# Moving the preparation of the two-part fc1 weights from the first tile's late-weight block to the second tile, on its own semaphore, with the late-weight counts renumbered

A Trainium2 kernel in raw Bass, reviewed for correctness before it was run.

## The reference

~~~python
import numpy as np
import jax
import jax.numpy as jnp
def _softmax(x, axis=-1):
    return jax.nn.softmax(x, axis=axis)
def _gelu(x):
    return jax.nn.gelu(x, approximate=True)
def _silu(x):
    return jax.nn.silu(x)
def _sigmoid(x):
    return jax.nn.sigmoid(x)
def _layernorm(x, axis=-1, eps=1e-05):
    m = jnp.mean(x, axis=axis, keepdims=True)
    v = jnp.var(x, axis=axis, keepdims=True)
    return (x - m) / jnp.sqrt(v + eps)
def _scatter_add(tgt, idx, src, axis=0):
    return tgt.at[idx].add(src)
def _segment_sum(src, seg, n):
    return jax.ops.segment_sum(src, seg, n)
kernel_name = 'mk_conv_seq_d1_conv_nchw256_r4_8aa79f'
def setup_inputs(seed: int=0):
    np.random.seed(seed)
    _w = jnp.asarray
    def _rec_inputs():
        import jax
        import jax.numpy as jnp
        _gk = jax.random.key(seed)
        x = -0.0003929 + 0.9999 * jax.random.normal(jax.random.fold_in(_gk, 1), (16, 64, 16, 16), jnp.float32)
        return x
    x = _rec_inputs()
    def _L0_conv_setup():
        import jax, jax.numpy as jnp
        import numpy as np
        C = 64
        HEADS = 8
        WIN = 8
        SHIFT = 4
        HIDDEN = int(C * 4.0)
        EPS = 1e-06
        def _ln2d(x, g, b):
            mu = jnp.mean(x, axis=1, keepdims=True)
            var = jnp.mean(jnp.square(x - mu), axis=1, keepdims=True)
            xh = (x - mu) * jax.lax.rsqrt(var + EPS)
            return xh * g[None, :, None, None] + b[None, :, None, None]
        def _window_partition(x, win):
            b, c, h, w = x.shape
            x = x.reshape(b, c, h // win, win, w // win, win)
            x = jnp.transpose(x, (0, 2, 4, 3, 5, 1))
            return x.reshape(-1, win * win, c)
        def _window_reverse(windows, win, h, w, b):
            c = windows.shape[-1]
            x = windows.reshape(b, h // win, w // win, win, win, c)
            x = jnp.transpose(x, (0, 5, 1, 3, 2, 4))
            return x.reshape(b, c, h, w)
        def _mha(x, in_w, in_b, out_w, out_b):
            nw, L, c = x.shape
            dh = c // HEADS
            qkv = x @ in_w.T + in_b
            q, k, v = jnp.split(qkv, 3, axis=-1)
            reshape_h = lambda t: t.reshape(nw, L, HEADS, dh).transpose(0, 2, 1, 3)
            q, k, v = (reshape_h(q), reshape_h(k), reshape_h(v))
            scores = jnp.einsum('nhid,nhjd->nhij', q, k) / jnp.sqrt(jnp.float32(dh)).astype(x.dtype)
            attn = jax.nn.softmax(scores, axis=-1)
            out = jnp.einsum('nhij,nhjd->nhid', attn, v)
            out = out.transpose(0, 2, 1, 3).reshape(nw, L, c)
            return out @ out_w.T + out_b
        key = jax.random.key(seed)
        ks = jax.random.split(key, 16)
        s = lambda fan: 1.0 / np.sqrt(fan)
        return {'x': jax.random.normal(ks[0], (16, C, 16, 16), jnp.float32), 'norm1_g': jnp.ones((C,), jnp.float32), 'norm1_b': jnp.zeros((C,), jnp.float32), 'in_w': jax.random.normal(ks[1], (3 * C, C), jnp.float32) * s(C), 'in_b': jnp.zeros((3 * C,), jnp.float32), 'out_w': jax.random.normal(ks[2], (C, C), jnp.float32) * s(C), 'out_b': jnp.zeros((C,), jnp.float32), 'proj_w': jax.random.normal(ks[3], (C, C), jnp.float32) * s(C), 'proj_b': jnp.zeros((C,), jnp.float32), 'norm2_g': jnp.ones((C,), jnp.float32), 'norm2_b': jnp.zeros((C,), jnp.float32), 'fc1_w': jax.random.normal(ks[4], (HIDDEN, C), jnp.float32) * s(C), 'fc1_b': jnp.zeros((HIDDEN,), jnp.float32), 'fc2_w': jax.random.normal(ks[5], (C, HIDDEN), jnp.float32) * s(HIDDEN), 'fc2_b': jnp.zeros((C,), jnp.float32)}
    _L0_conv_all = _L0_conv_setup()
    _L0_conv_in = {k: v for k, v in _L0_conv_all.items() if k in ('norm1_g', 'norm1_b', 'in_w', 'in_b', 'out_w', 'out_b', 'proj_w', 'proj_b', 'norm2_g', 'norm2_b', 'fc1_w', 'fc1_b', 'fc2_w', 'fc2_b')}
    del _L0_conv_all
    return {'x': x, 'L0_conv_norm1_g': _L0_conv_in['norm1_g'], 'L0_conv_norm1_b': _L0_conv_in['norm1_b'], 'L0_conv_in_w': _L0_conv_in['in_w'], 'L0_conv_in_b': _L0_conv_in['in_b'], 'L0_conv_out_w': _L0_conv_in['out_w'], 'L0_conv_out_b': _L0_conv_in['out_b'], 'L0_conv_proj_w': _L0_conv_in['proj_w'], 'L0_conv_proj_b': _L0_conv_in['proj_b'], 'L0_conv_norm2_g': _L0_conv_in['norm2_g'], 'L0_conv_norm2_b': _L0_conv_in['norm2_b'], 'L0_conv_fc1_w': _L0_conv_in['fc1_w'], 'L0_conv_fc1_b': _L0_conv_in['fc1_b'], 'L0_conv_fc2_w': _L0_conv_in['fc2_w'], 'L0_conv_fc2_b': _L0_conv_in['fc2_b']}
def reference(x, L0_conv_norm1_g, L0_conv_norm1_b, L0_conv_in_w, L0_conv_in_b, L0_conv_out_w, L0_conv_out_b, L0_conv_proj_w, L0_conv_proj_b, L0_conv_norm2_g, L0_conv_norm2_b, L0_conv_fc1_w, L0_conv_fc1_b, L0_conv_fc2_w, L0_conv_fc2_b):
    import jax
    import jax.numpy as jnp
    def _L0_conv_ref(x, norm1_g, norm1_b, in_w, in_b, out_w, out_b, proj_w, proj_b, norm2_g, norm2_b, fc1_w, fc1_b, fc2_w, fc2_b):
        import jax, jax.numpy as jnp
        import numpy as np
        C = 64
        HEADS = 8
        WIN = 8
        SHIFT = 4
        HIDDEN = int(C * 4.0)
        EPS = 1e-06
        def _ln2d(x, g, b):
            mu = jnp.mean(x, axis=1, keepdims=True)
            var = jnp.mean(jnp.square(x - mu), axis=1, keepdims=True)
            xh = (x - mu) * jax.lax.rsqrt(var + EPS)
            return xh * g[None, :, None, None] + b[None, :, None, None]
        def _window_partition(x, win):
            b, c, h, w = x.shape
            x = x.reshape(b, c, h // win, win, w // win, win)
            x = jnp.transpose(x, (0, 2, 4, 3, 5, 1))
            return x.reshape(-1, win * win, c)
        def _window_reverse(windows, win, h, w, b):
            c = windows.shape[-1]
            x = windows.reshape(b, h // win, w // win, win, win, c)
            x = jnp.transpose(x, (0, 5, 1, 3, 2, 4))
            return x.reshape(b, c, h, w)
        def _mha(x, in_w, in_b, out_w, out_b):
            nw, L, c = x.shape
            dh = c // HEADS
            qkv = x @ in_w.T + in_b
            q, k, v = jnp.split(qkv, 3, axis=-1)
            reshape_h = lambda t: t.reshape(nw, L, HEADS, dh).transpose(0, 2, 1, 3)
            q, k, v = (reshape_h(q), reshape_h(k), reshape_h(v))
            scores = jnp.einsum('nhid,nhjd->nhij', q, k) / jnp.sqrt(jnp.float32(dh)).astype(x.dtype)
            attn = jax.nn.softmax(scores, axis=-1)
            out = jnp.einsum('nhij,nhjd->nhid', attn, v)
            out = out.transpose(0, 2, 1, 3).reshape(nw, L, c)
            return out @ out_w.T + out_b
        shortcut = x
        xn = _ln2d(x, norm1_g, norm1_b)
        b, c, h, w = xn.shape
        win = min(WIN, h, w)
        pad_h = (win - h % win) % win
        pad_w = (win - w % win) % win
        if pad_h or pad_w:
            xn = jnp.pad(xn, ((0, 0), (0, 0), (0, pad_h), (0, pad_w)))
        hp, wp = (xn.shape[2], xn.shape[3])
        shifted = 0 < SHIFT < win
        if shifted:
            xn = jnp.roll(xn, shift=(-SHIFT, -SHIFT), axis=(2, 3))
        windows = _window_partition(xn, win)
        attn_out = _mha(windows, in_w, in_b, out_w, out_b)
        attn_out = attn_out @ proj_w.T + proj_b
        y = _window_reverse(attn_out, win, hp, wp, b)
        if shifted:
            y = jnp.roll(y, shift=(SHIFT, SHIFT), axis=(2, 3))
        if pad_h or pad_w:
            y = y[:, :, :h, :w]
        y = shortcut + y
        z = _ln2d(y, norm2_g, norm2_b)
        z = jnp.einsum('bchw,oc->bohw', z, fc1_w) + fc1_b[None, :, None, None]
        z = jax.nn.gelu(z, approximate=False)
        z = jnp.einsum('bchw,oc->bohw', z, fc2_w) + fc2_b[None, :, None, None]
        return y + z
    def _gn(v, G=32, eps=1e-05):
        B_, C_, H_, W_ = v.shape
        g = v.reshape(B_, G, C_ // G, H_, W_)
        m = jnp.mean(g, axis=(2, 3, 4), keepdims=True)
        s = jnp.var(g, axis=(2, 3, 4), keepdims=True)
        return ((g - m) / jnp.sqrt(s + eps)).reshape(v.shape)
    def _ln_c(v, eps=1e-06):
        m = jnp.mean(v, axis=1, keepdims=True)
        s = jnp.var(v, axis=1, keepdims=True)
        return (v - m) / jnp.sqrt(s + eps)
    def _ln_t(v, eps=1e-05):
        m = jnp.mean(v, axis=-1, keepdims=True)
        s = jnp.var(v, axis=-1, keepdims=True)
        return (v - m) / jnp.sqrt(s + eps)
    def _to_tokens(v):
        B_, C_, H_, W_ = v.shape
        return v.reshape(B_, C_, H_ * W_).transpose(0, 2, 1)
    def _from_tokens(t, like):
        B_, C_, H_, W_ = like.shape
        return t.transpose(0, 2, 1).reshape(B_, C_, H_, W_)
    x = _L0_conv_ref(x, L0_conv_norm1_g, L0_conv_norm1_b, L0_conv_in_w, L0_conv_in_b, L0_conv_out_w, L0_conv_out_b, L0_conv_proj_w, L0_conv_proj_b, L0_conv_norm2_g, L0_conv_norm2_b, L0_conv_fc1_w, L0_conv_fc1_b, L0_conv_fc2_w, L0_conv_fc2_b)
    return x
_drawn_inputs = setup_inputs
def setup_inputs(seed=0):
    import zlib
    import numpy as np
    out = dict(_drawn_inputs(seed))
    spreads = {'L0_conv_norm1_g': (1.0, 0.2),
     'L0_conv_norm1_b': (0.0, 0.1),
     'L0_conv_in_b': (0.0, 0.1),
     'L0_conv_out_b': (0.0, 0.1),
     'L0_conv_proj_b': (0.0, 0.1),
     'L0_conv_norm2_g': (1.0, 0.2),
     'L0_conv_norm2_b': (0.0, 0.1),
     'L0_conv_fc1_b': (0.0, 0.1),
     'L0_conv_fc2_b': (0.0, 0.1)}
    factors = {}
    for name, (base, spread) in spreads.items():
        noise = np.random.default_rng([zlib.crc32(name.encode()), seed]).standard_normal(out[name].shape)
        drawn = base * np.exp(spread * noise) if base else spread * noise
        out[name] = jnp.asarray(drawn.astype(out[name].dtype))
    for name, factor in factors.items():
        out[name] = (out[name] * factor).astype(out[name].dtype)
    return out
~~~

## The kernel before

This version passed the check below.

~~~python
from contextlib import ExitStack
import numpy as np
import concourse.bass as bass
from concourse import mybir
F32 = mybir.dt.float32
F32R = mybir.dt.float32r
ALU = mybir.AluOpType
ACT = mybir.ActivationFunctionType
AX = mybir.AxisListType
B, C, HH, WW = 16, 64, 16, 16
WIN, SHIFT = 8, 4
HEADS = 8
D = C // HEADS
HIDDEN = 4 * C
EPS = 1e-6
P = 128
TOK = HH * WW
TILES = B // 2
L = WIN * WIN
PAIRS = TOK // L
BLK = TOK // P
GRP = BLK * 2
M2 = HIDDEN // P
STEP = 2 * TOK
STEPS = TILES // 2
ALL = TILES * TOK
MASK_SPLIT = 5
NV = 12
G1, B1, BQ, BV, OUTB, PROJB, G2, B2, FC2B, FC1B = 0, 1, 2, 4, 5, 6, 7, 8, 9, 10
NM = 12
EARLY = P + NM + NV + 3 * C
LATE = HIDDEN + M2 * C + 3 * P
def swin_block_kernel(nc, x_tok_d, x_ch_d, early_d, late_d, out_d):
    ctx = ExitStack()
    with ctx:
        def sb(name, shape, dtype=F32):
            return ctx.enter_context(nc.sbuf_tensor(name, shape, dtype))
        def bank(name):
            return ctx.enter_context(nc.psum_tensor(name, [P, 512], F32))
        def sem(name):
            return ctx.enter_context(nc.semaphore(name))
        x_tok = sb("x_tok", [P, ALL])
        x_ch = sb("x_ch", [P, ALL])
        early = sb("early", [P, EARLY])
        late = sb("late", [P, LATE])
        ident = early[:, 0:P]
        half_mask = early[:, P:P + 2]
        head_mask = early[:, P + 2:P + 2 + HEADS]
        row_mask = early[:, P + 10:P + 12]
        vec = early[:, P + NM:P + NM + NV]
        w_in_t = early[:, P + NM + NV:EARLY]
        w_fc1_t = late[:, 0:HIDDEN]
        w_fc2_t = late[:, HIDDEN:HIDDEN + M2 * C]
        w_v_x = late[0:C, LATE - 3 * P:LATE - 2 * P]
        out_w_x = late[0:C, LATE - 2 * P:LATE - P]
        proj_w_t = late[0:C, LATE - P:LATE]
        w_qk = sb("w_qk", [P, 2, P])
        w_v = sb("w_v", [P, P])
        b_qk = sb("b_qk", [P, 3])
        b_v = sb("b_v", [P, 1])
        w_out = sb("w_out", [P, 2, C])
        b_out = sb("b_out", [P, 1])
        w_fc1 = sb("w_fc1", [P, HIDDEN])
        w_fc1_r = sb("w_fc1_r", [P, 2, HIDDEN], F32R)
        b_fc1 = sb("b_fc1", [P, M2])
        zeros = sb("zeros", [P, P])
        stats1 = sb("stats1", [P, 2, GRP, 6])
        mv1 = sb("mv1", [P, 2, GRP, 2])
        var1 = sb("var1", [P, 2, GRP])
        rstd1 = sb("rstd1", [P, 2, GRP])
        stats2 = sb("stats2", [P, 2, GRP, 6])
        mv2 = sb("mv2", [P, 2, GRP, 2])
        var2 = sb("var2", [P, 2, GRP])
        rstd2 = sb("rstd2", [P, 2, GRP])
        minus_half = sb("minus_half", [P, GRP])
        xhat = sb("xhat", [P, 2, TOK])
        zhat = sb("zhat", [P, 2, TOK])
        xn = sb("xn", [P, 2, TOK])
        q_bd = sb("q_bd", [P, 2, PAIRS, P])
        k_ch = sb("k_ch", [P, 2, TOK])
        k_mask = sb("k_mask", [P, 2, PAIRS, HEADS, L])
        v_z = sb("v_z", [P, 2, PAIRS, P])
        row_max = sb("row_max", [P, 2, HEADS], F32R)
        minus_ident = sb("minus_ident", [P, P], F32R)
        probs = sb("probs", [P, 2, 512])
        probs_t = sb("probs_t", [P, 2, 512])
        row_sum = sb("row_sum", [P, 2, PAIRS, HEADS])
        recip = sb("recip", [P, PAIRS * HEADS])
        recip_x = sb("recip_x", [P, PAIRS * HEADS, 2 * D])
        recip_t = sb("recip_t", [P, 512])
        attn = sb("attn", [P, PAIRS, 2, L])
        y_all = sb("y_all", [P, ALL])
        z_all = sb("z_all", [P, 2, ALL], F32R)
        hidden = sb("hidden", [P, 2, 4, STEP])
        result = sb("result", [P, 2, STEP])
        ps_s = [bank("ps_s0"), bank("ps_s1")]
        ps_pt = bank("ps_pt")
        ps_u = [bank("ps_u0"), bank("ps_u1")]
        ps_m0, ps_m1, ps_m2 = bank("ps_m0"), bank("ps_m1"), bank("ps_m2")
        ps_h = [ps_m0, ps_u[0], ps_s[0], ps_s[1]]
        ps_f = [ps_pt, ps_u[1]]
        s_early, s_late = sem("s_early"), sem("s_late")
        s_xtok, s_xch = [sem(f"s_xtok{i}") for i in range(4)], sem("s_xch")
        s_zeros = sem("s_zeros")
        s_ident, s_kmask0, s_centred1, s_centred2 = (
            sem("s_ident"), sem("s_kmask0"), sem("s_centred1"), sem("s_centred2"))
        s_zero, s_wqkv, s_bps, s_bias, s_lps, s_latew = (
            sem("s_zero"), sem("s_wqkv"), sem("s_bps"), sem("s_bias"), sem("s_lps"), sem("s_latew"))
        s_st1, s_mv1, s_var1, s_rstd1, s_xhat, s_x1, s_xn = (
            sem("s_st1"), sem("s_mv1"), sem("s_var1"), sem("s_rstd1"), sem("s_xhat"), sem("s_x1"), sem("s_xn"))
        s_qk, s_qkch, s_kmask, s_v, s_vz = (
            sem("s_qk"), sem("s_qkch"), sem("s_kmask"), sem("s_v"), sem("s_vz"))
        s_scores, s_max, s_shifted, s_exp, s_sum, s_pt, s_ptsb, s_pv = (
            sem("s_scores"), sem("s_max"), sem("s_shifted"), sem("s_exp"), sem("s_sum"), sem("s_pt"),
            sem("s_ptsb"), sem("s_pv"))
        s_recip, s_recx, s_r, s_rsb, s_attn, s_proj, s_y, s_yt = (
            sem("s_recip"), sem("s_recx"), sem("s_r"), sem("s_rsb"), sem("s_attn"), sem("s_proj"),
            sem("s_y"), sem("s_yt"))
        s_st2, s_mv2, s_var2, s_rstd2, s_zhat, s_zt, s_z, s_zlow = (
            sem("s_st2"), sem("s_mv2"), sem("s_var2"), sem("s_rstd2"), sem("s_zhat"), sem("s_zt"), sem("s_z"),
            sem("s_zlow"))
        s_fc1, s_gelu, s_fc2, s_res = sem("s_fc1"), sem("s_gelu"), sem("s_fc2"), sem("s_res")
        s_out = [sem(f"s_out{s}") for s in range(STEPS)]
        XTOK = [(0, 1), (1, 2), (2, 4), (4, 8)]
        def xtok_load(k):
            return next(i for i, (a, b) in enumerate(XTOK) if a <= k < b)
        def columns(s):
            n = 2 if s == STEPS - 1 else 1
            return [slice(i * STEP // n, (i + 1) * STEP // n) for i in range(n)]
        def out_bank(s, i):
            return ps_m2 if i else ps_f[s % 2]
        def tile_ok(k):
            return 0 <= k < TILES
        block = ctx.enter_context(nc.Block())
        @block.sync
        def _(sp):
            for i, (a, b) in enumerate(XTOK):
                if i == 2:
                    sp.dma_start(late[:], late_d).then_inc(s_late, 16)
                sp.dma_start(x_tok[:, a * TOK:b * TOK], x_tok_d[:, a * TOK:b * TOK]).then_inc(s_xtok[i], 16)
            sp.dma_start(x_ch[:], x_ch_d).then_inc(s_xch, 16)
            for s in range(STEPS):
                for i, c in enumerate(columns(s)):
                    sp.wait_ge(s_res, s + 1 + i)
                    sp.dma_start(out_d[:, s * STEP + c.start:s * STEP + c.stop],
                                 result[:, s % 2, c]).then_inc(s_out[s], 16)
            for s in range(STEPS):
                sp.wait_ge(s_out[s], 16 * len(columns(s)))
        @block.tensor
        def _(pe):
            def scores(k, b, p):
                if k == 0 and p % 2 == 0:
                    pe.wait_ge(s_kmask, p // 2 + 1)
                    pe.wait_ge(s_kmask0, p // 2 + 1)
                if k >= 1 and p == 0:
                    pe.wait_ge(s_kmask, k + 2)
                if p == 0:
                    pe.wait_ge(s_qkch, 3 * k + 3)
                if k * PAIRS + p >= 2:
                    pe.wait_ge(s_exp, k * PAIRS + p - 1)
                nc.tensor.matmul(ps_s[p % 2][:], q_bd[:, b, p, :],
                                 k_mask[:, b, p].rearrange("q h j -> q (h j)"),
                                 start=True, stop=True).then_inc(s_scores, 1)
            def shift_scores(k, b, p):
                if k * PAIRS + p == 0:
                    pe.wait_ge(s_ident, 1)
                pe.wait_ge(s_max, k * PAIRS + p + 1)
                nc.tensor.matmul(ps_s[p % 2][:], minus_ident[:],
                                 row_max[:, p % 2, :].unsqueeze(2).to_broadcast([P, HEADS, L]),
                                 start=False, stop=True, skip_group_check=True).then_inc(s_shifted, 1)
            def transpose_probs(k, b, p):
                pe.wait_ge(s_exp, k * PAIRS + p + 1)
                if k * PAIRS + p >= 1:
                    pe.wait_ge(s_ptsb, k * PAIRS + p)
                for hp in range(4):
                    ins = nc.tensor.transpose(ps_pt[:, hp * P:(hp + 1) * P],
                                              probs[:, p % 2, hp * P:(hp + 1) * P], ident)
                ins.then_inc(s_pt, 1)
            def weigh_values(k, b, p):
                pe.wait_ge(s_ptsb, k * PAIRS + p + 1)
                if p == 0:
                    pe.wait_ge(s_vz, 4 * k + 4)
                    if k >= 2:
                        pe.wait_ge(s_attn, k - 1)
                for hp in range(4):
                    ins = nc.tensor.matmul(ps_u[b][32 * hp:32 * hp + 32, p * P:(p + 1) * P],
                                           v_z[:, b, p, 32 * hp:32 * hp + 32],
                                           probs_t[:, p % 2, hp * P:(hp + 1) * P],
                                           start=True, stop=True, tile_position=(0, 32 * hp))
                ins.then_inc(s_pv, 1)
            def x_transpose(k, b):
                pe.wait_ge(s_xhat, k + 1)
                if k >= 1:
                    pe.wait_ge(s_vz, 4 * k)
                for n in range(BLK):
                    ins = nc.tensor.transpose(ps_m0[:, n * P:(n + 1) * P],
                                              xhat[:, b, n * P:(n + 1) * P], ident)
                ins.then_inc(s_x1, 1)
            def project_qk(k, b):
                pe.wait_ge(s_xn, k + 1)
                for i in range(2):
                    ins = nc.tensor.matmul(ps_m0[:, i * TOK:(i + 1) * TOK], w_qk[:, i, :], xn[:, b, :],
                                           start=True, stop=True)
                ins.then_inc(s_qk, 1)
            def project_v(k, b):
                pe.wait_ge(s_qkch, 3 * k + 3)
                for n in range(BLK):
                    ins = nc.tensor.matmul(ps_m0[:, n * P:(n + 1) * P], xn[:, b, n * P:(n + 1) * P], w_v[:],
                                           start=True, stop=True)
                ins.then_inc(s_v, 1)
            def recip_transpose(k, b):
                pe.wait_ge(s_recx, k + 1)
                if k >= 2:
                    pe.wait_ge(s_zlow, 2 * k - 2)
                for p in range(PAIRS):
                    ins = nc.tensor.transpose(
                        ps_m1[:, p * P:(p + 1) * P],
                        recip_x[:, p * HEADS:(p + 1) * HEADS, :].rearrange("q h e -> q (h e)"), ident)
                ins.then_inc(s_r, 1)
            def project_out(k, b):
                pe.wait_ge(s_attn, k + 1)
                if k == 0:
                    pe.wait_ge(s_latew, 3)
                if k >= 1:
                    pe.wait_ge(s_centred2, k)
                for w in range(2):
                    ins = nc.tensor.matmul(ps_m2[C * w:C * w + C, 0:TOK], w_out[:, w, :], attn[:, :, w, :],
                                           start=True, stop=True)
                ins.then_inc(s_proj, 1)
            def y_transpose(k, b):
                pe.wait_ge(s_y, k + 1)
                for n in range(BLK):
                    ins = nc.tensor.transpose(ps_m2[:, n * P:(n + 1) * P],
                                              y_all[:, k * TOK + n * P:k * TOK + (n + 1) * P], ident)
                ins.then_inc(s_yt, 1)
            def z_transpose(k, b):
                pe.wait_ge(s_zhat, k + 1)
                pe.wait_ge(s_rsb, k + 1 + tile_ok(k + 1))
                for n in range(BLK):
                    ins = nc.tensor.transpose(ps_m1[:, n * P:(n + 1) * P],
                                              zhat[:, b, n * P:(n + 1) * P], ident)
                ins.then_inc(s_zt, 1)
            def fc1(s, ns=range(4)):
                pe.wait_ge(s_zlow, 4 * s + 4)
                if s == 0:
                    pe.wait_ge(s_latew, 8)
                for n in ns:
                    w, m = n // M2, n % M2
                    if s >= 1:
                        pe.wait_ge(s_gelu, 4 * (s - 1) + n + 1)
                    for part in range(2):
                        ins = nc.tensor.matmul(ps_h[n][:], w_fc1_r[:, part, m * P:(m + 1) * P],
                                               z_all[:, w, s * STEP:(s + 1) * STEP],
                                               start=(part == 0), stop=(part == 1))
                    ins.then_inc(s_fc1, 1)
            def fc2(s):
                if s >= 2:
                    pe.wait_ge(s_res, s - 1)
                pe.wait_ge(s_gelu, 4 * s + 4)
                for i, c in enumerate(columns(s)):
                    for m in range(M2):
                        for w in range(2):
                            ins = nc.tensor.matmul(out_bank(s, i)[C * w:C * w + C, c], w_fc2_t[:, m * C:(m + 1) * C],
                                                   hidden[:, s % 2, w * M2 + m, c],
                                                   start=(m == 0), stop=(m == M2 - 1))
                    ins.then_inc(s_fc2, 1)
            def bias_of_v():
                pe.wait_ge(s_latew, 6)
                for w in range(2):
                    ins = nc.tensor.matmul(ps_m2[C * w:C * w + C, C + 4:C + 5], w_out[:, w, :], b_v[:],
                                           start=True, stop=True)
                ins.then_inc(s_lps, 1)
            def tile(t, b):
                last = t == TILES - 1
                for p in range(PAIRS):
                    nk, nb, np_ = (t, b, p + 1) if p + 1 < PAIRS else (t + 1, 1 - b, 0)
                    more = not (last and p == PAIRS - 1)
                    if more and (t, p) != (0, 0):
                        scores(nk, nb, np_)
                    transpose_probs(t, b, p)
                    if p >= 1:
                        weigh_values(t, b, p - 1)
                    elif tile_ok(t - 1):
                        weigh_values(t - 1, 1 - b, PAIRS - 1)
                    if p == 0:
                        if tile_ok(t + 1):
                            project_qk(t + 1, 1 - b)
                        if tile_ok(t - 2):
                            y_transpose(t - 2, b)
                    if p == 1 and tile_ok(t - 1):
                        recip_transpose(t - 1, 1 - b)
                    if p == 2 and tile_ok(t + 1):
                        project_v(t + 1, 1 - b)
                    if p == 2 and t == 0:
                        bias_of_v()
                    if p == 3:
                        if tile_ok(t - 1):
                            project_out(t - 1, 1 - b)
                        if tile_ok(t + 2):
                            x_transpose(t + 2, b)
                        if tile_ok(t - 2):
                            z_transpose(t - 2, b)
                    if last and p >= 2:
                        fc1(0, range(p - 2, p - 1))
                    if more:
                        shift_scores(nk, nb, np_)
            def warm_up(columns):
                for _ in range(columns // P):
                    nc.tensor.matmul(ps_pt[:, 0:P], zeros[:], zeros[:], start=True, stop=True)
            pe.wait_ge(s_zeros, 1)
            warm_up(6 * P)
            pe.wait_ge(s_early, 16)
            for i in range(2):
                for w in range(2):
                    ins = nc.tensor.matmul(ps_u[1][C * w:C * w + C, i:i + 1], w_in_t[0:C, i * C:(i + 1) * C],
                                           vec[0:C, B1:B1 + 1], start=True, stop=True)
            ins.then_inc(s_bps, 1)
            warm_up(4 * P)
            x_transpose(0, 0)
            warm_up(2 * P)
            pe.wait_ge(s_wqkv, 4)
            project_qk(0, 0)
            pe.wait_ge(s_late, 16)
            nc.tensor.matmul(ps_m2[:, 0:C], out_w_x, proj_w_t[:, 0:C], start=True, stop=True)
            nc.tensor.matmul(ps_m2[:, C:C + 1], proj_w_t, vec[0:C, OUTB:OUTB + 1],
                             start=True, stop=True)
            for m in range(M2):
                nc.tensor.matmul(ps_m2[:, C + 1 + m:C + 2 + m], w_fc1_t[0:C, m * P:(m + 1) * P],
                                 vec[0:C, B2:B2 + 1], start=True, stop=True)
            nc.tensor.matmul(ps_m2[:, C + 3:C + 4], w_v_x, vec[0:C, B1:B1 + 1],
                             start=True, stop=True).then_inc(s_lps, 1)
            warm_up(4 * P)
            project_v(0, 0)
            scores(0, 0, 0)
            x_transpose(1, 1)
            scores(0, 0, 1)
            shift_scores(0, 0, 0)
            for t in range(TILES):
                tile(t, t % 2)
            weigh_values(TILES - 1, 1, PAIRS - 1)
            y_transpose(TILES - 2, 0)
            recip_transpose(TILES - 1, 1)
            fc1(0, range(2, 4))
            project_out(TILES - 1, 1)
            fc1(1, range(1))
            z_transpose(TILES - 2, 0)
            y_transpose(TILES - 1, 1)
            fc1(1, range(1, 4))
            fc2(0)
            fc1(2, range(2))
            z_transpose(TILES - 1, 1)
            fc1(2, range(2, 4))
            fc2(1)
            fc1(3)
            fc2(2)
            fc2(3)
        @block.vector
        def _(dve):
            def bn_stats(k, b, groups, src, stats_b, s_st):
                for n in groups:
                    nc.vector.bn_stats(stats_b[:, b, n, :], src[:, n * C:(n + 1) * C]).then_inc(s_st, 1)
            def bn_aggr(k, b, stats_b, mv_b, s_st, s_mv):
                dve.wait_ge(s_st, GRP * k + GRP)
                for n in range(GRP):
                    ins = nc.vector.bn_aggr(mv_b[:, b, n, :], stats_b[:, b, n, :])
                ins.then_inc(s_mv, 1)
            def groups(ap):
                return ap.rearrange("q (n c) -> q n c", n=GRP)
            def centre(k, b, dst, src, mv_b, s_mv, s_done):
                dve.wait_ge(s_mv, k + 1)
                nc.vector.tensor_tensor(groups(dst[:, b, :]), groups(src),
                                        mv_b[:, b, :, 0:1].to_broadcast([P, GRP, C]),
                                        op=ALU.subtract).then_inc(s_done, 1)
            def scale(k, b, dst, rstd_b, s_centred, s_rstd, s_done):
                dve.wait_ge(s_centred, k + 1)
                dve.wait_ge(s_rstd, k + 1)
                nc.vector.tensor_tensor(groups(dst[:, b, :]), groups(dst[:, b, :]),
                                        rstd_b[:, b, :].unsqueeze(2).to_broadcast([P, GRP, C]),
                                        op=ALU.mult).then_inc(s_done, 1)
            def x_of(k):
                return x_tok[:, k * TOK:(k + 1) * TOK]
            def ln1_stats(k, b):
                dve.wait_ge(s_xtok[xtok_load(k)], 16)
                bn_stats(k, b, range(GRP), x_of(k), stats1, s_st1)
            def ln1_aggr(k, b):
                if k >= 2:
                    dve.wait_ge(s_rstd1, k - 1)
                bn_aggr(k, b, stats1, mv1, s_st1, s_mv1)
            def ln1_centre(k, b):
                if k >= 2:
                    dve.wait_ge(s_x1, k - 1)
                centre(k, b, xhat, x_of(k), mv1, s_mv1, s_centred1)
            def ln1_scale(k, b):
                scale(k, b, xhat, rstd1, s_centred1, s_rstd1, s_xhat)
            def ln2_stats(k, b):
                dve.wait_ge(s_yt, k + 1)
                bn_stats(k, b, range(GRP), ps_m2[:, 0:TOK], stats2, s_st2)
                bn_aggr(k, b, stats2, mv2, s_st2, s_mv2)
            def ln2_centre(k, b):
                if k >= 2:
                    dve.wait_ge(s_zt, k - 1)
                centre(k, b, zhat, ps_m2[:, 0:TOK], mv2, s_mv2, s_centred2)
            def ln2_scale(k, b):
                scale(k, b, zhat, rstd2, s_centred2, s_rstd2, s_zhat)
            def z_low(k, b):
                for w in range(2):
                    dve.wait_ge(s_z, 2 * k + w + 1)
                    nc.vector.tensor_tensor(z_all[C:P, w, k * TOK:(k + 1) * TOK], ps_m1[w * C:(w + 1) * C, 0:TOK],
                                            z_all[0:C, w, k * TOK:(k + 1) * TOK],
                                            op=ALU.subtract).then_inc(s_zlow, 1)
            def find_max(k, b, p):
                dve.wait_ge(s_scores, k * PAIRS + p + 1)
                if k * PAIRS + p >= 2:
                    dve.wait_ge(s_shifted, k * PAIRS + p - 1)
                nc.vector.tensor_reduce(row_max[:, p % 2, :], ps_s[p % 2][:].rearrange("q (h j) -> q h j", h=HEADS),
                                        axis=AX.X, op=ALU.max).then_inc(s_max, 1)
            def sum_rows(k, b, p):
                dve.wait_ge(s_exp, k * PAIRS + p + 1)
                nc.vector.tensor_reduce(row_sum[:, b, p, :],
                                        probs[:, p % 2, :].rearrange("q (h j) -> q h j", h=HEADS),
                                        axis=AX.X, op=ALU.add).then_inc(s_sum, 1)
            def reciprocal(k, b):
                dve.wait_ge(s_sum, PAIRS * k + PAIRS)
                if k >= 1:
                    dve.wait_ge(s_recx, k)
                nc.vector.reciprocal(recip[:], row_sum[:, b].rearrange("q p h -> q (p h)")).then_inc(s_recip, 1)
            def normalise_attn(k, b):
                dve.wait_ge(s_pv, PAIRS * k + PAIRS)
                dve.wait_ge(s_rsb, k + 1)
                if k >= 1:
                    dve.wait_ge(s_proj, k)
                nc.vector.tensor_tensor(attn[:].rearrange("q p w i -> q (p w i)"), ps_u[b][:], recip_t[:],
                                        op=ALU.mult).then_inc(s_attn, 1)
            def residual(k, b):
                dve.wait_ge(s_proj, k + 1)
                if k == 0:
                    dve.wait_ge(s_xch, 16)
                    dve.wait_ge(s_latew, 9)
                nc.vector.scalar_tensor_tensor(y_all[:, k * TOK:(k + 1) * TOK], ps_m2[:, 0:TOK], b_out[:, 0:1],
                                               x_ch[:, k * TOK:(k + 1) * TOK],
                                               op0=ALU.add, op1=ALU.add).then_inc(s_y, 1)
            def finish(s):
                dve.wait_ge(s_y, 2 * s + 2)
                if s >= 2:
                    dve.wait_ge(s_out[s - 2], 16)
                for i, c in enumerate(columns(s)):
                    dve.wait_ge(s_fc2, s + 1 + i)
                    nc.vector.scalar_tensor_tensor(result[:, s % 2, c], out_bank(s, i)[:, c], vec[:, FC2B:FC2B + 1],
                                                   y_all[:, s * STEP + c.start:s * STEP + c.stop],
                                                   op0=ALU.add, op1=ALU.add).then_inc(s_res, 1)
            def tile(t, b):
                last = t == TILES - 1
                for p in range(PAIRS):
                    if p + 1 < PAIRS:
                        find_max(t, b, p + 1)
                    elif not last:
                        find_max(t + 1, 1 - b, 0)
                    if p == 0:
                        if tile_ok(t - 2):
                            residual(t - 2, b)
                        if tile_ok(t - 3):
                            z_low(t - 3, 1 - b)
                    if p == 2 and tile_ok(t - 1):
                        normalise_attn(t - 1, 1 - b)
                    if p == 3 and tile_ok(t - 2):
                        ln2_scale(t - 2, b)
                    sum_rows(t, b, p)
                    if t == 0 and p == 1:
                        late_weights()
                    if t == 0 and p == 3:
                        late_bias()
                    if p == 1:
                        if tile_ok(t - 2):
                            ln2_stats(t - 2, b)
                        if tile_ok(t + 2):
                            ln1_centre(t + 2, b)
                    if p == 2:
                        if tile_ok(t - 2):
                            ln2_centre(t - 2, b)
                        if tile_ok(t + 2):
                            ln1_scale(t + 2, b)
                    if p == 3:
                        reciprocal(t, b)
                        if tile_ok(t + 3):
                            ln1_stats(t + 3, 1 - b)
                            ln1_aggr(t + 3, 1 - b)
            def late_weights():
                dve.wait_ge(s_late, 16)
                nc.vector.tensor_scalar(w_fc1[:], w_fc1_t, vec[:, G2:G2 + 1], None, op0=ALU.mult).then_inc(s_latew, 1)
                dve.wait_ge(s_lps, 1)
                for w in range(2):
                    nc.vector.tensor_scalar(w_out[:, w, :], ps_m2[:, 0:C], row_mask[:, w:w + 1], None,
                                            op0=ALU.mult).then_inc(s_latew, 1)
                nc.vector.tensor_tensor(b_fc1[:], ps_m2[:, C + 1:C + 1 + M2], vec[:, FC1B:FC1B + M2],
                                        op=ALU.add).then_inc(s_latew, 1)
                nc.vector.tensor_tensor(b_out[:], ps_m2[:, C:C + 1], vec[:, PROJB:PROJB + 1],
                                        op=ALU.add).then_inc(s_latew, 1)
                nc.vector.tensor_tensor(b_v[:], ps_m2[:, C + 3:C + 4], vec[:, BV:BV + 1],
                                        op=ALU.add).then_inc(s_latew, 1)
                dve.wait_ge(s_latew, 1)
                nc.vector.tensor_copy(w_fc1_r[:, 0, :], w_fc1[:]).then_inc(s_latew, 1)
                dve.wait_ge(s_latew, 7)
                nc.vector.tensor_tensor(w_fc1_r[:, 1, :], w_fc1[:], w_fc1_r[:, 0, :], op=ALU.subtract).then_inc(s_latew, 1)
            def late_bias():
                dve.wait_ge(s_latew, 5)
                dve.wait_ge(s_lps, 2)
                nc.vector.tensor_tensor(b_out[:], b_out[:], ps_m2[:, C + 4:C + 5], op=ALU.add).then_inc(s_latew, 1)
            def mask_k_first(half):
                dve.wait_ge(s_qkch, 1)
                for h in range(MASK_SPLIT):
                    ins = nc.vector.tensor_scalar(k_mask[:, 0, 2 * half:2 * half + 2, h, :],
                                                  k_ch[:, 0, half * P:(half + 1) * P].rearrange("q (p j) -> q p j", p=2),
                                                  head_mask[:, h:h + 1], None, op0=ALU.mult)
                ins.then_inc(s_kmask0, 1)
            nc.vector.memset(zeros[:], 0.0).then_inc(s_zeros, 1)
            ln1_stats(0, 0)
            ln1_aggr(0, 0)
            ln1_centre(0, 0)
            dve.wait_ge(s_early, 16)
            for w in range(2):
                nc.vector.tensor_scalar(w_qk[:, :, w * C:(w + 1) * C],
                                        w_in_t[:, 0:2 * C].rearrange("q (s e) -> q s e", s=2),
                                        vec[:, G1:G1 + 1], half_mask[:, w:w + 1],
                                        op0=ALU.mult, op1=ALU.mult).then_inc(s_wqkv, 1)
            ln1_scale(0, 0)
            for w in range(2):
                nc.vector.tensor_scalar(w_v[:].rearrange("q (h w d) -> q h w d", w=2, d=D)[:, :, w, :],
                                        w_in_t[:, 2 * C:3 * C].rearrange("q (h d) -> q h d", d=D),
                                        vec[:, G1:G1 + 1], half_mask[:, w:w + 1],
                                        op0=ALU.mult, op1=ALU.mult).then_inc(s_wqkv, 1)
            dve.wait_ge(s_bps, 1)
            nc.vector.tensor_tensor(b_qk[:, 0:2], ps_u[1][:, 0:2], vec[:, BQ:BQ + 2], op=ALU.add).then_inc(s_bias, 1)
            dve.wait_ge(s_bias, 1)
            nc.vector.tensor_scalar(b_qk[:, 2:3], b_qk[:, 0:1], float(D) ** -0.5, None,
                                    op0=ALU.mult).then_inc(s_bias, 1)
            nc.vector.tensor_scalar(minus_ident[:], ident, -1.0, None, op0=ALU.mult).then_inc(s_ident, 1)
            ln1_stats(1, 1)
            ln1_aggr(1, 1)
            ln1_centre(1, 1)
            mask_k_first(0)
            ln1_scale(1, 1)
            mask_k_first(1)
            find_max(0, 0, 0)
            ln1_stats(2, 0)
            ln1_aggr(2, 0)
            for t in range(TILES):
                tile(t, t % 2)
            residual(TILES - 2, 0)
            z_low(TILES - 3, 1)
            ln2_stats(TILES - 2, 0)
            ln2_centre(TILES - 2, 0)
            normalise_attn(TILES - 1, 1)
            ln2_scale(TILES - 2, 0)
            residual(TILES - 1, 1)
            z_low(TILES - 2, 0)
            ln2_stats(TILES - 1, 1)
            ln2_centre(TILES - 1, 1)
            ln2_scale(TILES - 1, 1)
            finish(0)
            z_low(TILES - 1, 1)
            finish(1)
            finish(2)
            finish(3)
        @block.scalar
        def _(act):
            def evacuate_xn(k, b):
                act.wait_ge(s_x1, k + 1)
                if k >= 2:
                    act.wait_ge(s_v, k - 1)
                nc.scalar.activation(xn[:, b, :], ps_m0[:, 0:TOK], ACT.Copy).then_inc(s_xn, 1)
            def evacuate_k(k, b):
                act.wait_ge(s_qk, k + 1)
                if k >= 2:
                    act.wait_ge(s_kmask, k)
                nc.scalar.activation(k_ch[:, b, :], ps_m0[:, TOK:2 * TOK], ACT.Identity,
                                     bias=b_qk[:, 1:2]).then_inc(s_qkch, 1)
            def evacuate_q(k, b):
                if k >= 2:
                    act.wait_ge(s_scores, PAIRS * k - PAIRS)
                for w in range(2):
                    r = slice(C * w, C * w + C)
                    nc.scalar.activation(q_bd[r, b, :, w * L:(w + 1) * L],
                                         ps_m0[r, 0:TOK].rearrange("q (p i) -> q p i", p=PAIRS),
                                         ACT.Identity, bias=b_qk[r, 2:3], scale=float(D) ** -0.5).then_inc(s_qkch, 1)
            def evacuate_v(k, b):
                act.wait_ge(s_v, k + 1)
                if k >= 2:
                    act.wait_ge(s_pv, PAIRS * k - PAIRS)
                for r in range(2):
                    for u in range(2):
                        c = slice(2 * D * u, 2 * D * u + 2 * D)
                        nc.scalar.activation(
                            v_z[L * u:L * u + L, b].rearrange("q (n r) (a e) -> q r n a e", r=2, e=4 * D)[:, r, :, :, c],
                            ps_m0[L * r:L * r + L, 0:TOK].rearrange("q (n a e) -> q n a e", n=BLK, e=4 * D)[:, :, :, c],
                            ACT.Copy).then_inc(s_vz, 1)
            def exponentiate(k, b, p):
                act.wait_ge(s_shifted, k * PAIRS + p + 1)
                if k * PAIRS + p >= 2:
                    act.wait_ge(s_pt, k * PAIRS + p - 1)
                    act.wait_ge(s_sum, k * PAIRS + p - 1)
                nc.scalar.activation(probs[:, p % 2, :], ps_s[p % 2][:], ACT.Exp).then_inc(s_exp, 1)
            def evacuate_pt(k, b, p):
                act.wait_ge(s_pt, k * PAIRS + p + 1)
                if k * PAIRS + p >= 2:
                    act.wait_ge(s_pv, k * PAIRS + p - 1)
                nc.scalar.activation(probs_t[:, p % 2, :], ps_pt[:], ACT.Copy).then_inc(s_ptsb, 1)
            def evacuate_r(k, b):
                act.wait_ge(s_r, k + 1)
                if k >= 1:
                    act.wait_ge(s_attn, k)
                nc.scalar.activation(recip_t[:], ps_m1[:], ACT.Copy).then_inc(s_rsb, 1)
            def evacuate_z(k, b):
                act.wait_ge(s_zt, k + 1)
                for w in range(2):
                    nc.scalar.activation(z_all[0:C, w, k * TOK:(k + 1) * TOK], ps_m1[w * C:(w + 1) * C, 0:TOK],
                                         ACT.Copy).then_inc(s_z, 1)
            def gelu(s, ns=range(4)):
                for n in ns:
                    act.wait_ge(s_fc1, 4 * s + n + 1)
                    if s >= 2:
                        act.wait_ge(s_fc2, s - 1)
                    nc.scalar.activation(hidden[:, s % 2, n, :], ps_h[n][:], ACT.Gelu,
                                         bias=b_fc1[:, n % M2:n % M2 + 1]).then_inc(s_gelu, 1)
            def tile(t, b):
                last = t == TILES - 1
                for p in range(PAIRS):
                    evacuate_pt(t, b, p)
                    if p == 0 and tile_ok(t + 1):
                        evacuate_k(t + 1, 1 - b)
                    if p + 1 < PAIRS:
                        exponentiate(t, b, p + 1)
                    elif not last:
                        exponentiate(t + 1, 1 - b, 0)
                    if p == 1 and tile_ok(t - 1):
                        evacuate_r(t - 1, 1 - b)
                    if p == 0 and tile_ok(t + 1):
                        evacuate_q(t + 1, 1 - b)
                    if p == 2 and tile_ok(t + 1):
                        evacuate_v(t + 1, 1 - b)
                    if p == 3:
                        if tile_ok(t + 2):
                            evacuate_xn(t + 2, b)
                        if tile_ok(t - 2):
                            evacuate_z(t - 2, b)
            act.dma_start(early[:], early_d).then_inc(s_early, 16)
            evacuate_xn(0, 0)
            act.wait_ge(s_bias, 2)
            act.wait_ge(s_zero, 3)
            evacuate_k(0, 0)
            evacuate_q(0, 0)
            evacuate_v(0, 0)
            exponentiate(0, 0, 0)
            evacuate_xn(1, 1)
            for t in range(TILES):
                tile(t, t % 2)
            act.wait_ge(s_latew, 4)
            gelu(0, range(1))
            evacuate_r(TILES - 1, 1)
            gelu(0, range(1, 3))
            evacuate_z(TILES - 2, 0)
            gelu(0, range(3, 4))
            gelu(1)
            gelu(2, range(2))
            evacuate_z(TILES - 1, 1)
            gelu(2, range(2, 4))
            gelu(3)
        @block.gpsimd
        def _(pool):
            def rstd(k, b, mv_b, var_b, rstd_b, s_mv, s_var, s_rstd):
                pool.wait_ge(s_mv, k + 1)
                nc.gpsimd.tensor_scalar(var_b[:, b, :], mv_b[:, b, :, 1], 1.0, EPS,
                                        op0=ALU.mult, op1=ALU.add).then_inc(s_var, 1)
                pool.wait_ge(s_var, k + 1)
                nc.gpsimd.tensor_tensor(rstd_b[:, b, :], var_b[:, b, :], minus_half[:],
                                        op=ALU.pow).then_inc(s_rstd, 1)
            def rstd_1(k, b):
                rstd(k, b, mv1, var1, rstd1, s_mv1, s_var1, s_rstd1)
            def rstd_2(k, b):
                rstd(k, b, mv2, var2, rstd2, s_mv2, s_var2, s_rstd2)
            def mask_k(k, b, pairs, heads):
                pool.wait_ge(s_qkch, 3 * k + 1)
                if k >= 2:
                    pool.wait_ge(s_scores, PAIRS * k - PAIRS)
                n = len(pairs)
                for h in heads:
                    ins = nc.gpsimd.tensor_scalar(
                        k_mask[:, b, pairs[0]:pairs[0] + n, h, :],
                        k_ch[:, b, pairs[0] * L:(pairs[0] + n) * L].rearrange("q (p j) -> q p j", p=n),
                        head_mask[:, h:h + 1], 0.0, op0=ALU.mult, op1=ALU.add)
                ins.then_inc(s_kmask, 1)
            def expand_recip(k, b):
                pool.wait_ge(s_recip, k + 1)
                if k >= 1:
                    pool.wait_ge(s_r, k)
                nc.gpsimd.tensor_scalar(recip_x[:], recip[:].unsqueeze(2).to_broadcast([P, PAIRS * HEADS, 2 * D]),
                                        1.0, 0.0, op0=ALU.mult, op1=ALU.add).then_inc(s_recx, 1)
            def tile(t, b):
                if tile_ok(t - 1):
                    expand_recip(t - 1, 1 - b)
                if tile_ok(t + 2):
                    rstd_1(t + 2, b)
                if tile_ok(t + 1):
                    mask_k(t + 1, 1 - b, range(PAIRS), range(HEADS))
                if tile_ok(t - 2):
                    rstd_2(t - 2, b)
            nc.gpsimd.memset(minus_half[:], -0.5).then_inc(s_zero, 1)
            nc.gpsimd.memset(q_bd[:], 0.0).then_inc(s_zero, 1)
            nc.gpsimd.memset(v_z[:], 0.0).then_inc(s_zero, 1)
            pool.wait_ge(s_zero, 1)
            rstd_1(0, 0)
            rstd_1(1, 1)
            pool.wait_ge(s_early, 16)
            mask_k(0, 0, range(0, 2), range(MASK_SPLIT, HEADS))
            mask_k(0, 0, range(2, 4), range(MASK_SPLIT, HEADS))
            for t in range(TILES):
                tile(t, t % 2)
            expand_recip(TILES - 1, 1)
            rstd_2(TILES - 2, 0)
            rstd_2(TILES - 1, 1)
def kernel(**inputs):
    import concourse.bacc as bacc
    from concourse.bass_utils import run_bass_kernel_spmd
    a = {k.replace("L0_conv_", ""): np.asarray(v) for k, v in inputs.items()}
    f = a["x"].dtype
    xr = np.roll(a["x"], (-SHIFT, -SHIFT), (2, 3)).reshape(2, TILES, C, HH // WIN, WIN, WW // WIN, WIN)
    x_ch = xr.transpose(0, 2, 1, 3, 5, 4, 6).reshape(P, ALL)
    x_tok = xr.transpose(5, 4, 6, 1, 3, 0, 2).reshape(P, ALL)
    q = np.arange(P)
    ident = np.eye(P, dtype=f)
    masks = np.zeros((P, NM), f)
    masks[q, q // C] = 1
    masks[q, 2 + q % C // D] = 1
    masks[q, 10 + q // D % 2] = 1
    def heads_twice(v):
        return v.reshape(-1, HEADS, 1, D).repeat(2, 2).reshape(-1, P)
    def twice(v):
        return np.concatenate([v, v], 0)
    in_b = a["in_b"].reshape(3, C)
    vecs = np.stack([twice(a["norm1_g"]), twice(a["norm1_b"]), twice(in_b[0]), twice(in_b[1]), heads_twice(in_b[2])[0],
                     twice(a["out_b"]), twice(a["proj_b"]), twice(a["norm2_g"]), twice(a["norm2_b"]),
                     twice(a["fc2_b"]), a["fc1_b"][:P], a["fc1_b"][P:]], 1)
    early = np.concatenate([ident, masks, vecs, twice(a["in_w"].T)], 1)
    proj_w_t = np.concatenate([a["proj_w"].T, a["proj_w"].T], 1)
    late = np.concatenate([twice(a["fc1_w"].T),
                           a["fc2_w"].T.reshape(M2, P, C).transpose(1, 0, 2).reshape(P, M2 * C),
                           twice(heads_twice(a["in_w"][2 * C:].T)), twice(heads_twice(a["out_w"])),
                           twice(proj_w_t)], 1)
    nc = bacc.Bacc("TRN2", target_bir_lowering=False, num_devices=1)
    arrays, args = {}, []
    for name, v in (("x_tok_d", x_tok), ("x_ch_d", x_ch), ("early_d", early), ("late_d", late)):
        arrays[name] = np.ascontiguousarray(v)
        args.append(nc.dram_tensor(name, v.shape, mybir.dt.from_np(v.dtype), kind="ExternalInput").ap())
    args.append(nc.dram_tensor("out_d", (P, ALL), F32, kind="ExternalOutput").ap())
    swin_block_kernel(nc, *args)
    r = run_bass_kernel_spmd(nc, [arrays], core_ids=[0])
    out = np.asarray(r.results[0]["out_d"]).reshape(2, C, TILES, HH // WIN, WW // WIN, WIN, WIN)
    out = out.transpose(0, 2, 1, 3, 5, 4, 6).reshape(B, C, HH, WW)
    return np.roll(out, (SHIFT, SHIFT), (2, 3))
~~~

## The change

The vector engine prepares the layer-norm-scaled fc1 weights as a rounded part plus a remainder, and fc1 only needs them in the last tile. The change takes those three instructions out of `late_weights`, which runs in tile 0 where the pipeline is still filling, and puts them in `split_fc1`, called in tile 1. They count on a new semaphore `s_wfc1`. The remaining late-weight steps keep `s_latew`, and every wait on it is lowered to the new position of the instruction it stands for.

~~~diff
--- before.py
+++ after.py
@@ -101,8 +101,9 @@
         ps_f = [ps_pt, ps_u[1]]
         s_early, s_late = sem("s_early"), sem("s_late")
         s_xtok, s_xch = [sem(f"s_xtok{i}") for i in range(4)], sem("s_xch")
         s_zeros = sem("s_zeros")
+        s_wfc1 = sem("s_wfc1")
         s_ident, s_kmask0, s_centred1, s_centred2 = (
             sem("s_ident"), sem("s_kmask0"), sem("s_centred1"), sem("s_centred2"))
         s_zero, s_wqkv, s_bps, s_bias, s_lps, s_latew = (
             sem("s_zero"), sem("s_wqkv"), sem("s_bps"), sem("s_bias"), sem("s_lps"), sem("s_latew"))
@@ -219,9 +220,9 @@
                 ins.then_inc(s_r, 1)
             def project_out(k, b):
                 pe.wait_ge(s_attn, k + 1)
                 if k == 0:
-                    pe.wait_ge(s_latew, 3)
+                    pe.wait_ge(s_latew, 2)
                 if k >= 1:
                     pe.wait_ge(s_centred2, k)
                 for w in range(2):
                     ins = nc.tensor.matmul(ps_m2[C * w:C * w + C, 0:TOK], w_out[:, w, :], attn[:, :, w, :],
@@ -242,9 +243,9 @@
                 ins.then_inc(s_zt, 1)
             def fc1(s, ns=range(4)):
                 pe.wait_ge(s_zlow, 4 * s + 4)
                 if s == 0:
-                    pe.wait_ge(s_latew, 8)
+                    pe.wait_ge(s_wfc1, 3)
                 for n in ns:
                     w, m = n // M2, n % M2
                     if s >= 1:
                         pe.wait_ge(s_gelu, 4 * (s - 1) + n + 1)
@@ -264,9 +265,9 @@
                                                    hidden[:, s % 2, w * M2 + m, c],
                                                    start=(m == 0), stop=(m == M2 - 1))
                     ins.then_inc(s_fc2, 1)
             def bias_of_v():
-                pe.wait_ge(s_latew, 6)
+                pe.wait_ge(s_latew, 5)
                 for w in range(2):
                     ins = nc.tensor.matmul(ps_m2[C * w:C * w + C, C + 4:C + 5], w_out[:, w, :], b_v[:],
                                            start=True, stop=True)
                 ins.then_inc(s_lps, 1)
@@ -434,9 +435,9 @@
             def residual(k, b):
                 dve.wait_ge(s_proj, k + 1)
                 if k == 0:
                     dve.wait_ge(s_xch, 16)
-                    dve.wait_ge(s_latew, 9)
+                    dve.wait_ge(s_latew, 6)
                 nc.vector.scalar_tensor_tensor(y_all[:, k * TOK:(k + 1) * TOK], ps_m2[:, 0:TOK], b_out[:, 0:1],
                                                x_ch[:, k * TOK:(k + 1) * TOK],
                                                op0=ALU.add, op1=ALU.add).then_inc(s_y, 1)
             def finish(s):
@@ -468,8 +469,11 @@
                     if t == 0 and p == 1:
                         late_weights()
                     if t == 0 and p == 3:
                         late_bias()
+                    if t == 1 and p == 1:
+                        dve.wait_ge(s_late, 16)
+                        split_fc1()
                     if p == 1:
                         if tile_ok(t - 2):
                             ln2_stats(t - 2, b)
                         if tile_ok(t + 2):
@@ -484,10 +488,8 @@
                         if tile_ok(t + 3):
                             ln1_stats(t + 3, 1 - b)
                             ln1_aggr(t + 3, 1 - b)
             def late_weights():
-                dve.wait_ge(s_late, 16)
-                nc.vector.tensor_scalar(w_fc1[:], w_fc1_t, vec[:, G2:G2 + 1], None, op0=ALU.mult).then_inc(s_latew, 1)
                 dve.wait_ge(s_lps, 1)
                 for w in range(2):
                     nc.vector.tensor_scalar(w_out[:, w, :], ps_m2[:, 0:C], row_mask[:, w:w + 1], None,
                                             op0=ALU.mult).then_inc(s_latew, 1)
@@ -496,16 +498,18 @@
                 nc.vector.tensor_tensor(b_out[:], ps_m2[:, C:C + 1], vec[:, PROJB:PROJB + 1],
                                         op=ALU.add).then_inc(s_latew, 1)
                 nc.vector.tensor_tensor(b_v[:], ps_m2[:, C + 3:C + 4], vec[:, BV:BV + 1],
                                         op=ALU.add).then_inc(s_latew, 1)
-                dve.wait_ge(s_latew, 1)
-                nc.vector.tensor_copy(w_fc1_r[:, 0, :], w_fc1[:]).then_inc(s_latew, 1)
-                dve.wait_ge(s_latew, 7)
-                nc.vector.tensor_tensor(w_fc1_r[:, 1, :], w_fc1[:], w_fc1_r[:, 0, :], op=ALU.subtract).then_inc(s_latew, 1)
             def late_bias():
-                dve.wait_ge(s_latew, 5)
+                dve.wait_ge(s_latew, 4)
                 dve.wait_ge(s_lps, 2)
                 nc.vector.tensor_tensor(b_out[:], b_out[:], ps_m2[:, C + 4:C + 5], op=ALU.add).then_inc(s_latew, 1)
+            def split_fc1():
+                nc.vector.tensor_scalar(w_fc1[:], w_fc1_t, vec[:, G2:G2 + 1], None, op0=ALU.mult).then_inc(s_wfc1, 1)
+                dve.wait_ge(s_wfc1, 1)
+                nc.vector.tensor_copy(w_fc1_r[:, 0, :], w_fc1[:]).then_inc(s_wfc1, 1)
+                dve.wait_ge(s_wfc1, 2)
+                nc.vector.tensor_tensor(w_fc1_r[:, 1, :], w_fc1[:], w_fc1_r[:, 0, :], op=ALU.subtract).then_inc(s_wfc1, 1)
             def mask_k_first(half):
                 dve.wait_ge(s_qkch, 1)
                 for h in range(MASK_SPLIT):
                     ins = nc.vector.tensor_scalar(k_mask[:, 0, 2 * half:2 * half + 2, h, :],
@@ -652,9 +656,9 @@
             exponentiate(0, 0, 0)
             evacuate_xn(1, 1)
             for t in range(TILES):
                 tile(t, t % 2)
-            act.wait_ge(s_latew, 4)
+            act.wait_ge(s_latew, 3)
             gelu(0, range(1))
             evacuate_r(TILES - 1, 1)
             gelu(0, range(1, 3))
             evacuate_z(TILES - 2, 0)
~~~

## The check

The check is the build for the chip, then a run in the instruction-level simulator with its race detector on. The run must end, and the outputs must be finite and agree with the reference within bounds. The ways it can end:

A. it passes
B. a data race: two accesses to the same memory (SBUF, PSUM or DRAM) that nothing orders, a PSUM bank conflict among them
C. a semaphore race: a wait that different increments can meet, or an increment or clear that is not ordered with a wait and can change what the wait sees
D. deadlock or hang: instructions wait on each other for ever, whether the build finds the cycle, the simulator stops, or the run times out
E. NaN or inf turns up in an output or on the way
F. wrong values: finite, but they differ from the reference by more than the check allows
G. a read of memory that was never written or still holds another tile's data, or an access out of bounds
H. the build refuses the kernel: no space, an operand or instruction that the hardware rules do not allow, or a check of the builder such as low-precision accumulation
I. the chip stops the program with an error

## The review, before the run

The highest risk is the renumbering of `s_latew`, because a single wait left one off would release a reader early or hang it.

**Increments on `s_latew` after the change.** All come from the vector engine, in program order. They are `w_out` halves (1, 2), `b_fc1` (3), `b_out` (4), `b_v` (5) and the `late_bias` update of `b_out` (6). The total is 6.

**Waits on `s_latew`.**
- `project_out(0)` waits 2, so both `w_out` halves are written.
- `act.wait_ge(s_latew, 3)` stands before the first gelu and covers `b_fc1`.
- `late_bias` waits 4, which orders its in-place read of `b_out` after the write.
- `bias_of_v` waits 5, which covers `b_v` and `w_out`.
- `residual(0)` waits 6, which is the final `b_out`.

Each names the same instruction as before (old 3, 4, 5, 6, 9). No old wait is left over, and none exceeds the total.

**`s_wfc1`.** `split_fc1` runs once, at `t == 1 and p == 1`, and gives three increments. The copy waits 1 before it reads `w_fc1`. The subtraction waits 2 before it reads `w_fc1_r[:, 0, :]`. `fc1` with `s == 0` waits 3. The first fc1 call is `fc1(0, range(p - 2, p - 1))` in tile 7, so the split is long finished. Later fc1 steps follow on the same tensor queue.

**The `late` DMA.** `late_weights` lost `dve.wait_ge(s_late, 16)`. What remains there reads only `ps_m2`, `row_mask` and `vec`. The last two are in `early`, for which the vector engine waited at start-up. `w_fc1_t` is in `late`, and the call site of `split_fc1` waits `s_late` at 16. The tensor engine has its own `pe.wait_ge(s_late, 16)` before it uses `late`, fc2 weights included.

**`ps_m2`, the doubtful bank.** The tensor engine fills its columns and increments `s_lps`. `late_weights` waits 1 before it reads. `bias_of_v` then writes column `C + 4` of the same bank, so every vector read must be finished. The `b_v` instruction is the last reader and is increment 5, exactly the wait. `late_bias` reads that column after `s_lps` 2.

`project_out(0)` overwrites columns 0 to 255. Its `s_latew` wait covers only `w_out`, so the read in `late_bias` is ordered by `s_attn`. `normalise_attn(0)` comes in tile 1 at p 2, after `late_bias` in tile 0 at p 3 on the same in-order engine. The passing version relied on the same path. This deserves the least trust, but the change does not weaken it.

**Ordering lost with the removed self-waits.** The old `dve.wait_ge(s_latew, 7)` also let the vector engine see all earlier late-weight instructions as complete. `late_bias` still gets this: `s_lps` 2 is raised by a tensor instruction that waited for `s_latew` 5. The other same-engine read-after-write chains have their own waits, `s_st1`/`s_mv1`, `s_centred1`, `s_sum` and `s_y` among them. None leaned on 7.

**Deadlock.** The tensor engine blocks in tile 0 at p 2 on `s_latew` 5. The vector engine reaches those instructions at p 1 after `find_max(0, 0, 2)` and `sum_rows(0, 0, 1)`. The needed scores are issued in tensor p 1, and `s_lps` 1 was raised before the loop. In tile 1 `split_fc1` waits only on a finished DMA and on its own earlier increments. No cycle appears.

**Build.** One semaphore is added to 62 kernel-declared ones, under the 256 on the core, of which some are reserved. No buffer, shape, dtype or operand changes. `split_fc1` is defined before the loop calls `tile`.

**Values.** The three instructions and their operands are unchanged, and nothing reads `w_fc1` or `w_fc1_r` between the old and new positions. `zeros`, `q_bd` and `v_z` initialisation is untouched.

Chances: A 94%, B 2%, C 1%, D 1%, E 0.3%, F 0.7%, G 0.4%, H 0.5%, I 0.1%.

Forecast: A

## The result

The version passed the check.

## Which parts matter

Each of these was run through the same check:

- the change without its part at lines 223 to 246 (from `pe.wait_ge(s_latew, 3)`) of the kernel before: deadlocked ("DeadlockException: Deadlock detected! / simulate(): machine quiescent with 12 timeline(s) still parked — deadlock: /   core 0 I-1415: parked on SemWait { wait: SyncWait { sync_type: semaphore, id: 134, ant_name: Some("s_exp"), wait_mode: sem_ge_imm, wait_value: Some(32), wait_reg: None }, receive_overhead_ns: 7 }")
- the change without its part at lines 438 to 472 (from `dve.wait_ge(s_latew, 9)`) of the kernel before: deadlocked ("DeadlockException: Deadlock detected! / simulate(): machine quiescent with 19 timeline(s) still parked — deadlock: /   core 0 I-1075: parked on SemWait { wait: SyncWait { sync_type: semaphore, id: 118, ant_name: Some("s_latew"), wait_mode: sem_ge_imm, wait_value: Some(9), wait_reg: None }, receive_overhead_ns: 7 }")

## Why

**The renumbered counter.** After the change `s_latew` rises once for each of six vector instructions: two halves of `w_out` (1, 2), `b_fc1` (3), `b_out` (4), `b_v` (5) and the update of `b_out` in `late_bias` (6). The waits are 2 in `project_out`, 3 before the first gelu, 4 in `late_bias`, 5 in `bias_of_v` and 6 in `residual`. Each names the instruction that the old number named, and none exceeds six.

Two runs show what an old number above six does.

- Without the part that holds `residual`, the tool reports an instruction parked on `s_latew` with `wait_value: Some(9)`. Nine can no longer be reached. That part also holds the call of `split_fc1`, so `fc1` would have lacked its `s_wfc1` increments too; the printed line names only the first cause.
- Without the part that holds `project_out` and `fc1`, both old waits return: 3 and 8. Three is met, eight never is. On the tensor engine, tile 7 at p 2 issues `fc1(0, range(p - 2, p - 1))` before `shift_scores` of the last pair. Stuck in `fc1`, it never raises `s_shifted` to 32, so `exponentiate` of that pair cannot raise `s_exp` to 32. The printed line shows a wait for `s_exp` 32. Two places ask for it: `transpose_probs` of the last pair, which lies behind the stuck `fc1`, and `sum_rows` of that pair. So the parked one must be `sum_rows` on the vector engine, although the message does not print the engine.

**The moved weights.** `dve.wait_ge(s_late, 16)` moved with the instructions that read `late`. `late_weights` now reads only `ps_m2`, `row_mask` and `vec`; the latter two belong to `early`. Inside `split_fc1` the waits on `s_wfc1` for 1 and 2 order the copy and the subtraction after what they read. `pe.wait_ge(s_wfc1, 3)` in `fc1` covers both halves of `w_fc1_r`. The split stands in tile 1 and the first `fc1` in tile 7. A wait of 2 there would leave the remainder half unordered by that semaphore (not run).

**The bank `ps_m2`.** `bias_of_v` writes column `C + 4` of the bank that `late_weights` reads. The last of those reads is the one that makes `b_v`, increment 5, and `pe.wait_ge(s_latew, 5)` waits for it. A wait of 4 would release the matmul before `b_v` is ordered and while the bank may still be read (not run). A wait left at 6 would hang: `late_bias` gives the sixth increment, but first waits for `dve.wait_ge(s_lps, 2)`, and `bias_of_v` gives the second `s_lps` (not run).

`late_bias` updates `b_out` in place, ordered after its first write by its wait for 4. `residual` waits for 6, the finished value; 5 would name only `b_v` (not run).

**What stays open.** Neither run with a part left out separates the waits inside its part. No run tests the waits in `bias_of_v`, `late_bias` or before the first gelu alone. No timing is printed, so whether the move saves time is not shown.

## On a chip

The wait for 2 on `s_latew` in `project_out(0)` does not cover the read of `ps_m2` in `late_bias`; that read and the later overwrite are ordered through semaphores raised by vector instructions that come after `late_bias`, `s_attn` among them. This rests on the code, and no chip run is shown. The Trainium skill's SBUF page says VectorE instructions in a 2-port mode lock GpSimd out of the shared ports, so the moved fp32 instructions may delay GpSimd work in tile 1; the simulator pass gives no measure of that.

## The review in hindsight

The forecast was right. The deciding step was the recount: "The total is 6", followed by the list of waits and "No old wait is left over, and none exceeds the total." Both runs with a part left out hung on that point: one names a wait for 9 on `s_latew`, the other is explained by the old wait for 8 in `fc1`.

One sentence is too strong: "a single wait left one off would release a reader early or hang it." By the count, `project_out` left at 3, the gelu wait left at 4 and `late_bias` left at 5 would only wait for a somewhat later instruction that still arrives (none was run alone; the first run had `project_out` at 3 and, by the explanation above, got past it). Old numbers above the new total, and the one in `bias_of_v`, whose next increment depends on `bias_of_v` itself, are the dangerous leftovers.

## What to carry to other kernels

When instructions leave a shared counting semaphore, write out the new sequence of increments and match each wait to the instruction it names, then compare each wait with the new total. A leftover wait above the total hangs, as both runs with a part left out showed, and the printed waiter can be on a different semaphore from the wait that can never be met. Follow the code order of each engine back from the printed waiter to find the holder.
